# A change to a kernel

A Trainium2 kernel in raw Bass. Each change is traced through the code before it is run; then its result is given, and at the end why.

## The inputs

From the reference program:

~~~python
kernel_name = 'mk_seq_preln_d1_jaxref_r8_9670b2'
~~~

The reference program's inputs, by name, type and shape:

~~~text
L0_attn_x: float32 [16, 256, 128]
L0_attn_Wq: float32 [128, 128]
L0_attn_Wk: float32 [128, 128]
L0_attn_Wv: float32 [128, 128]
L0_attn_Wo: float32 [128, 128]
L0_ffn_Wqkv: float32 [6, 128, 3072]
L0_ffn_q_scale: float32 [6, 64]
L0_ffn_k_scale: float32 [6, 64]
L0_ffn_Wo: float32 [6, 1024, 128]
L0_ffn_ln_g: float32 [6, 128]
L0_ffn_ln_b: float32 [6, 128]
L0_ffn_W1: float32 [6, 128, 682]
L0_ffn_b1: float32 [6, 682]
L0_ffn_W2: float32 [6, 341, 128]
L0_ffn_b2: float32 [6, 128]
~~~

## The kernel

This version passes the check below. Parts that the changes do not touch are left out, as marked.

~~~python
from contextlib import ExitStack
import math
import concourse.bass as bass
from concourse import mybir
F32 = mybir.dt.float32
BF16 = mybir.dt.bfloat16
ALU = mybir.AluOpType
ACT = mybir.ActivationFunctionType
AX = mybir.AxisListType
P = 128
SEQS, SEQ, DIM = 16, 256, 128
TILES = SEQ // P
HA, DA = 16, 8
DEPTH, HEADS, DH = 6, 16, 64
INNER = HEADS * DH
PAIRS = HEADS // 2
WIN = 32
NWIN = P // WIN
FF = int(DIM * 4 * 2 / 3)
FCH = [(c, min(P, FF - c)) for c in range(0, FF, P)]
NF = len(FCH)
QK_SCALE = 8.0
A_SCALE = 1.0 / float(DA) ** 0.5
EPS = 1e-5
NORM_FLOOR = 1e-12
GUESS = 0.5 ** (1.0 / 3.0)
NEWTON = 1.5 / GUESS
TABLE_SET = "natural_log_exp_and_others"
def need(eng, sem, value):
    if isinstance(value, int) and value <= 0:
        return
    eng.wait_ge(sem, value)
def need_apart(eng, idle, sem, value):
    need(eng, sem, value)
    eng.sem_inc(idle, 1)
def build(nc, x_in, wq_t, wk_t, wv_t, wo_t, wqkv, q_scale, k_scale, wo2, ln_g, ln_b, w1, b1, w2, b2,
          c_ident, c_winmask, c_causal, c_headmask, c_rot, out):
    with ExitStack() as ctx:
        def sb(name, shape, dt=F32):
            return ctx.enter_context(nc.sbuf_tensor(name, shape, dt))
        def sem(name):
            return ctx.enter_context(nc.semaphore(name))
        ps = ctx.enter_context(nc.psum_tensor("ps", [P, 8, 512], F32))
        xres = sb("xres", [P, SEQS * TILES, DIM])
        x1 = sb("x1", [P, SEQS * TILES, DIM])
        ident = sb("ident", [P, P])
        ident_h = sb("ident_h", [P, P], BF16)
        wmask_f = sb("wmask_f", [P, 2, 2 * WIN])
        causal_f = sb("causal_f", [P, 2 * P])
        causal = sb("causal", [P, 2 * P], BF16)
# ... lines 51 to 64 left out
        SQ, QH = area1[:, 0, :], area1[:, 1, :]
        AQ = [area1[:, 2, :], sb("AQb", [P, 2048])[:, :]]
# ... lines 67 to 69 left out
        BQ = area2[:, 0:2048]
# ... lines 71 to 74 left out
        KM = area3[:, 0:2048].rearrange("p (b k n) -> p b k n", b=2, k=4)
# ... lines 76 to 79 left out
        qT = area4[:, 0:1024].rearrange("p (c n) -> p c n", c=PAIRS)
        kT = sb("kT", [P, PAIRS, WIN + SEQ])
        BD = sb("BD", [P, TILES, 3, HEADS, WIN])
        xst = sb("xst", [P, TILES, DIM])
# ... lines 84 to 87 left out
        G = sb("G", [P, NF, SEQ])
        H = sb("H", [P, NF, SEQ])
# ... lines 90 to 112 left out
        V = [a.rearrange("p (t n) -> p t n", t=TILES) for a in (area2[:, 2048:4096], area5[:, :])]
# ... lines 114 to 116 left out
        nmx = sb("nmx", [P, 2, HA])
        names = ("d_x d_x2 d_wa d_wap d_rot d_c d_wq d_wk d_wv d_qks d_wo d_ln d_ff d_out i_const i_zero i_pad i_dve i_pool i_sp i_guess i_pe d_id d_wav d_hm "
                 "a_lnc a_lnr a_lnn a_xh a_xt a_xe a_qk a_qe a_ke a_km a_v a_ve a_s a_mx a_e a_t a_te "
                 "a_pv a_oe a_rc a_mu a_td i_slot a_on a_wo a_x1 b_lnc b_lnr b_lnn "
                 "s_x s_st s_xt s_xe s_pq s_pk s_pv s_sqq s_sqk s_rq s_rk s_fl s_lg s_iv s_nw s_hq s_hk "
                 "s_aq s_ak s_bq s_bk s_rot s_tr s_te s_mk s_sc s_mx s_sub s_exp s_sum s_rl s_pn s_T "
                 "s_o s_oe s_ve s_wo s_r1 d_sh s_lnc s_lnr s_lnn s_ln s_xn s_xne s_h s_gl s_g s_y s_xc "
                 "s_tab s_ct s_nq s_nk s_n0 s_half d_wv1 d_bd0 d_bd1")
        S = {n: sem(n) for n in names.split()}
        (d_x, d_x2, d_wa, d_wap, d_rot, d_c, d_wq, d_wk, d_wv, d_qks, d_wo, d_ln, d_ff, d_out, i_const, i_zero, i_pad, i_dve, i_pool, i_sp, i_guess, i_pe, d_id, d_wav, d_hm,
         a_lnc, a_lnr, a_lnn, a_xh, a_xt, a_xe, a_qk, a_qe, a_ke, a_km, a_v, a_ve, a_s, a_mx, a_e, a_t, a_te,
         a_pv, a_oe, a_rc, a_mu, a_td, i_slot, a_on, a_wo, a_x1, b_lnc, b_lnr, b_lnn,
         s_x, s_st, s_xt, s_xe, s_pq, s_pk, s_pv, s_sqq, s_sqk, s_rq, s_rk, s_fl, s_lg, s_iv, s_nw, s_hq, s_hk,
         s_aq, s_ak, s_bq, s_bk, s_rot, s_tr, s_te, s_mk, s_sc, s_mx, s_sub, s_exp, s_sum, s_rl, s_pn, s_T,
         s_o, s_oe, s_ve, s_wo, s_r1, d_sh, s_lnc, s_lnr, s_lnn, s_ln, s_xn, s_xne, s_h, s_gl, s_g, s_y, s_xc,
         s_tab, s_ct, s_nq, s_nk, s_n0, s_half, d_wv1, d_bd0, d_bd1) = [S[n] for n in names.split()]
        cosp = ps[:, 2, 0:SEQ].rearrange("p (t j d) -> p t j d", t=TILES, j=2)
        small = ps[:, 2, SEQ:SEQ + 192].rearrange("p (t a h) -> p t a h", t=TILES, a=3)
        lnp = ps[:, 2, 448:452].rearrange("p (a t) -> p a t", t=TILES)
        TR = [ps[:, 6, :], ps[:, 7, :]]
        N_CONST = 2
        N_WA = 2
        N_FF = 8
        N_BAND = (2 * NWIN - 1, 2 * NWIN)
        d_bd = (d_bd0, d_bd1)
        block = ctx.enter_context(nc.Block())
        def attention_steps(eng, a_step):
            a_step(0, 0, True, False, False)
            a_step(1, 1, True, True, False)
            with eng.Fori(0, SEQS // 2 - 1) as k:
                for odd in range(2):
                    a_step(eng.snap(2 * k + (2 + odd)), odd, True, True, True)
            a_step(SEQS, 0, False, True, True)
        NPAIR = HA // 2
        NBLK = 12
        TURNED = ("00", "10", "01", "11", "12", "20", "02", "30", "31", "32", "21", "22")
        BY_ACT = ("00", "10", "01", "02")
        BY_DVE = ("11", "12", "20", "30", "31", "32", "21", "22")
        SCORE_BANK = {j: 2 * s for j, s in ((7, 0), (0, 1), (1, 2), (2, 0), (3, 1), (4, 2), (5, 1), (6, 2))}
        VALUE_BANK = 0
        TURN = {x: TR[s] for x, s in (("x", 0), ("01", 1), ("qk", 0), ("11", 1), ("12", 0), ("out", 1), ("20", 0), ("02", 1),
                                      ("30", 0), ("31", 1), ("32", 0), ("21", 1), ("22", 0), ("v", 1), ("00", 0), ("10", 1))}
        def pair_heads(j):
            return [(2 * (j % 2) + b, j // 2) for b in range(2)]
        def turned(n, b):
            return NBLK * n + TURNED.index(b) + 1
        def by_act(n, b):
            return len(BY_ACT) * n + BY_ACT.index(b) + 1
        def by_dve(n, b):
            return len(BY_DVE) * n + BY_DVE.index(b) + 1
        def block_home(b):
            k = int(b[0])
            return (P0k[:, k, :, 0:P], P0k[:, k, :, P:SEQ], P1k[:, k, :, :])[int(b[1])]
        def block_seen(b):
            return TURN[b].rearrange("p (h q) -> p h q", h=4)
        UNITS = DEPTH * SEQS
        STATIC = 4
        HOME = {"x": 1, "xn": 7, "h0": 7, "h1": 0, "h2": 3, "y": 3, "out": 6,
                "Q00": 0, "Q01": 1, "Q10": 7, "Q11": 4, "K00": 3, "K01": 0, "K10": 6, "K11": 4,
                "V00": 5, "V01": 0, "V10": 7, "V11": 6,
                "q00": 6, "q01": 6, "q10": 6, "q11": 6, "k00": 0, "k01": 7, "k10": 1, "k11": 1}
        SCORE_HOME = (5, 4)
        VALUE_HOME = ((7, 0), (7, 1))
        PARTS = {"Q": ("00", "01", "10", "11"), "K": ("00", "01", "11", "10"), "V": ("00", "10", "11", "01")}
        TURNS = ("k01", "q01", "k00", "q00", "k10", "q10", "k11", "q11")
        EVICTED = ("k01", "q01", "k00", "q00", "q10", "k10", "k11", "q11")
        MASKED = ("01", "00", "10", "11")
        SUBTRACTED = ("01", "00", "11", "10")
        def home(x):
            return ps[:, HOME[x], :]
        def nth(n, order, x):
            return len(order) * n + order.index(x) + 1
        def upto(n):
            return min(n, UNITS - 1) if isinstance(n, int) else n
        def live(n):
            return [0 <= n - lag < UNITS for lag in range(4)]
        def stack_steps(eng, step, lags):
            for L in range(DEPTH):
                for u in range(STATIC):
                    step(L * SEQS + u, u, u % 2, live(L * SEQS + u), L)
                with eng.Fori(0, (SEQS - 2 - STATIC) // 2) as k:
                    for odd in range(2):
                        step(eng.snap(L * SEQS + 2 * k + (STATIC + odd)), 2 * k + (STATIC + odd), odd, [True] * 4, L)
                for u in (SEQS - 2, SEQS - 1):
                    step(L * SEQS + u, u, u % 2, live(L * SEQS + u), L)
            for u in range(lags):
                step(UNITS + u, u, u % 2, live(UNITS + u), DEPTH)
        def stack_steps_straight(step, lags):
            for n in range(UNITS + lags):
                u = n % SEQS
                step(n, u, u % 2, live(n), n // SEQS)
        def layer_of(u, lag, layer):
            return layer - 1 if isinstance(u, int) and u < lag else layer
        def place(h):
            return (h % 2) * PAIRS + h // 2
        def unit(u, back):
            if isinstance(u, int):
                k = (u - back) % SEQS * TILES
                return slice(k, k + TILES)
            return bass.ds((u - back) * TILES, TILES)
        @block.sync
        def _(sp):
# ... lines 219 to 233 left out
            def load_scales(l):
                sp.dma_start(qks[:, 0, :], q_scale[l].partition_broadcast(P)).then_inc(d_qks, 16)
                sp.dma_start(qks[:, 1, :], k_scale[l].partition_broadcast(P)).then_inc(d_qks, 16)
            def load_wo(l):
                sp.dma_start(Wo[:, :, :], wo2[l].rearrange("(c p) n -> p c n", p=P)).then_inc(d_wo, 16)
            def load_ln(l):
                sp.dma_start(lng[:, :], ln_g[l].unsqueeze(1)).then_inc(d_ln, 16)
                sp.dma_start(lnb[:, :], ln_b[l].unsqueeze(1)).then_inc(d_ln, 16)
            def load_ff(l):
# ... lines 243 to 247 left out
                for half in range(2):
                    sp.dma_start(b1s[:, half, 0:NF - 1],
                                 b1[l][half * FF:half * FF + last[0]].rearrange("(c p) -> p c", p=P),
                                 allow_slow_non_contiguous=True).then_inc(d_ff, 16)
                    sp.dma_start(b1s[0:last[1], half, NF - 1:NF],
                                 b1[l][half * FF + last[0]:(half + 1) * FF].unsqueeze(1)).then_inc(d_ff, 16)
# ... lines 254 to 257 left out
            def band(n, t):
                need_apart(sp, i_sp, s_T, 2 * n + t + 1)
                for w in range(NWIN):
                    rows = slice(32 * w, 32 * w + 32)
                    sp.dma_start(BD[rows, t, w % 2, :, :], PTr[t][rows, 1, :, :]).then_inc(d_bd[t], 16)
                    if w:
                        sp.dma_start(BD[32 * w - 32:32 * w, t, 2 - w % 2, :, :], PTr[t][rows, 0, :, :]).then_inc(d_bd[t], 16)
                if t:
                    sp.dma_start(BD[P - WIN:P, 0, 2, :, :], PTr[t][0:WIN, 0, :, :]).then_inc(d_bd[t], 16)
            def shift(n):
                need_apart(sp, i_sp, s_r1, n + 1)
                c = P - 16
                sp.dma_start(x2s[1:c + 1, :, 2, :], x2s[0:c, :, 1, :]).then_inc(d_sh, 16)
                sp.dma_start(x2s[c + 1:P, :, 2, :], x2s[c:P - 1, :, 1, :]).then_inc(d_sh, 16)
                sp.dma_start(x2s[0:1, 1, 2, :], x2s[P - 1:P, 0, 1, :]).then_inc(d_sh, 16)
# ... lines 273 to 298 left out
        def _(pool):
# ... lines 300 to 316 left out
            def spread_k(n, par):
                need(pool, a_ke, n + 1)
                need(pool, a_s, NPAIR * (n - 1))
                pool.tensor_tensor(KM[:, par, :, :], AkT[:, :].unsqueeze(1).broadcast_to([P, 4, SEQ]),
                                   slotmask[:, :].unsqueeze(2).broadcast_to([P, 4, SEQ]), ALU.mult).then_inc(a_km, 1)
            def a_step(n, par, head, mid, tail):
                if head:
                    spread_k(n, par)
                    if isinstance(n, int) and n == 0:
                        pool.memset(kT[:, :, :], 0.0).then_inc(i_zero, 1)
                        pool.memset(BD[:, :, :, :, :], 0.0).then_inc(i_zero, 1)
            attention_steps(pool, a_step)
            def make_cosines(l):
                pool.wait_ge(d_qks, 32 * l + 32)
                pool.wait_ge(d_rot, 16)
                need(pool, s_ct, l)
                for j in range(2):
                    sc = qks[:, j, :].unsqueeze(1).broadcast_to([P, TILES, DH])
                    pool.tensor_tensor(ctab[:, :, j, :], rot[:, :, 2 * j, :], sc, ALU.mult).then_inc(s_tab, 1)
            def make_sines(l):
                need(pool, s_bq, l * (2 * SEQS * TILES))
                need(pool, s_bk, l * (2 * SEQS * TILES))
                h = DH // 2
                for j in range(2):
                    sc = qks[:, j, :].unsqueeze(1).broadcast_to([P, TILES, DH])
                    pool.tensor_tensor(tab[:, :, j, 0:h], rot[:, :, 2 * j + 1, 0:h], sc[:, :, h:DH],
                                       ALU.mult).then_inc(s_tab, 1)
                    pool.tensor_tensor(tab[:, :, j, h:DH], rot[:, :, 2 * j + 1, h:DH], sc[:, :, 0:h],
                                       ALU.mult).then_inc(s_tab, 1)
                pool.wait_ge(s_tab, 6 * l + 6)
            def stage_x(n, u):
                need(pool, s_xt, n)
                need_apart(pool, i_pool, s_x, n + 1)
                pool.tensor_copy(xst[:, :, :], xres[:, unit(u, 0), :]).then_inc(s_st, 1)
            def keep_x2(n, u, last):
                need_apart(pool, i_pool, s_r1, n + 1)
                x2 = x2s[:, :, 0:2, :].rearrange("p t a e -> p t (a e)")
                if last:
                    whole = x1[:, unit(u, 3), :]
                    pool.tensor_tensor(whole, whole, x2, ALU.add).then_inc(s_xc, 1)
                else:
                    pool.tensor_copy(xres[:, unit(u, 3), :], x2).then_inc(s_xc, 1)
            def sines(n, t, j):
                col = slice(j * INNER, (j + 1) * INNER)
                h = DH // 2
                q4 = QH[:, col].rearrange("p (h d) -> p h d", d=DH)
                b4 = BQ[:, col].rearrange("p (h d) -> p h d", d=DH)
                s4 = tab[:, t, j, :].unsqueeze(1).broadcast_to([P, HEADS, DH])
                need(pool, (s_hq, s_hk)[j], 4 * n + 2 * t + 2)
                need(pool, s_rot, 4 * n + 1 + j if t else 4 * n - j)
                for here, there in ((slice(0, h), slice(h, DH)), (slice(h, DH), slice(0, h))):
                    pool.tensor_tensor(b4[:, :, here], q4[:, :, there], s4[:, :, here], ALU.mult).then_inc((s_bq, s_bk)[j], 1)
            def rotated(n, t, j):
                T = 2 * n + t
                col = slice(j * INNER, (j + 1) * INNER)
                need(pool, (s_bq, s_bk)[j], 2 * T + 2)
                need(pool, (s_aq, s_ak)[j], T + 1)
                pool.tensor_tensor(AQ[t][:, col], AQ[t][:, col], BQ[:, col], ALU.add).then_inc(s_rot, 1)
            def over_norms(n, j):
                a3 = AQ[0][:, j * INNER:(j + 1) * INNER].rearrange("p (h d) -> p h d", d=DH)
                if j:
                    need(pool, s_nw, 8 * n + 4)
                need(pool, s_rot, 4 * n + 1 + j)
                pool.tensor_tensor(a3, a3, inv0[:, j * HEADS:(j + 1) * HEADS].unsqueeze(2).broadcast_to([P, HEADS, DH]),
                                   ALU.mult).then_inc(s_n0, 1)
            def normalise(n, t):
                T = 2 * n + t
                need(pool, s_rl, T + 1)
                p3 = Pr[:, t, :].rearrange("p (h k) -> p h k", h=HEADS)
                pool.tensor_tensor(p3, p3, lsum[:, 1, :].unsqueeze(2).broadcast_to([P, HEADS, 2 * WIN]),
                                   ALU.mult).then_inc(s_pn, 1)
# ... lines 388 to 419 left out
        def _(act):
            act.dma_start(Wa[:, 0, :], wq_t).then_inc(d_wa, 16)
            act.preload_act_table_set(TABLE_SET)
            def load_qkv(l, part, done):
                col = slice(part * INNER, (part + 1) * INNER)
                act.dma_start(Wqkv[:, col], wqkv[l][:, col]).then_inc(done, 16)
            def load_v(l, half, done):
                col = slice(2 * INNER + 512 * half, 2 * INNER + 512 * half + 512)
                act.dma_start(Wqkv[:, col], wqkv[l][:, col]).then_inc(done, 16)
            def rsqrt_guess(n, ready, lsem, m, w):
                need(act, ready, 2 * n + 2)
                act.activation(w[:, 1, :], m[:, :, 1], ACT.Ln, bias=eps_c).then_inc(lsem, 1)
                need(act, lsem, 2 * n + 1)
                act.activation(w[:, 2, :], w[:, 1, :], ACT.Exp, bias=guess_c, scale=-0.5).then_inc(lsem, 1)
            def a_x_evac(n):
                need(act, a_xt, n + 1)
                need(act, a_v, n)
                act.activation(xhT[:, :], TURN["x"][:, 0:SEQ], ACT.Copy).then_inc(a_xe, 1)
            def a_qk_evac(n, par):
                need(act, a_qk, n + 1)
                need(act, a_s, NPAIR * (n - 1))
                act.activation(AqT[:, par, :], TURN["qk"][:, 0:SEQ], ACT.Copy, scale=A_SCALE).then_inc(a_qe, 1)
                need(act, a_km, n)
                act.activation(AkT[:, :], TURN["qk"][:, SEQ:2 * SEQ], ACT.Copy).then_inc(a_ke, 1)
            def a_values(n):
                need(act, a_v, n + 1)
                need(act, a_pv, n)
                act.activation(Vp[:, :, :, 0:DA],
                               TURN["v"][:, 0:SEQ].rearrange("p (t h d) -> p t h d", t=TILES, d=DA), ACT.Copy).then_inc(a_ve, 1)
            def a_exp(n, j):
                need(act, a_mx, NPAIR * n + j + 1)
                for b, (g, k) in enumerate(pair_heads(j)):
                    h, bank = 4 * g + k, SCORE_BANK[j] + b
                    act.activation(E0[:, h, :], ps[:, bank, 0:P], ACT.Exp, bias=nmx[:, 0, h:h + 1])
                    last = act.activation(E1[:, h, :], ps[:, bank, P:P + SEQ], ACT.Exp, bias=nmx[:, 1, h:h + 1])
                last.then_inc(a_e, 1)
            def a_evac(n, b):
                need(act, a_t, turned(n, b))
                act.activation(block_home(b), block_seen(b), ACT.Copy).then_inc(a_te, 1)
# ... lines 459 to 500 left out
            def x_evac(n, par):
                h = DIM // 2
                need(act, s_xt, n + 1)
                act.activation(xsT[0:h, par, 0:SEQ], home("x")[0:h, 0:SEQ], ACT.Copy)
                act.activation(xsT[h:DIM, par, 1:SEQ + 1], home("x")[h:DIM, 0:SEQ], ACT.Copy).then_inc(s_xe, 1)
            def exps(n, t):
                need(act, s_sub, 4 * n + 2 * t + 2)
                act.activation(Pr[:, t, :], Pr[:, t, :], ACT.Exp).then_inc(s_exp, 1)
            def gelus(n, c):
                m = FCH[c][1]
                need(act, s_h, 3 * n + c + 1)
                act.activation(G[0:m, c, :], home(f"h{c}")[0:m, SEQ:2 * SEQ], ACT.Gelu,
                               bias=b1s[0:m, 1, c:c + 1]).then_inc(s_gl, 1)
# ... lines 514 to 528 left out
            def squares(n, t, j):
                col = slice(j * INNER, (j + 1) * INNER)
                need(act, (s_hq, s_hk)[j], 4 * n + 2 * t + 2)
                act.activation(SQ[:, col], QH[:, col], ACT.Square).then_inc((s_sqq, s_sqk)[j], 1)
            def norm_guess(n, t):
                T = 2 * n + t
                need(act, s_fl, T + 1)
                act.activation(ss[:, 2, :], ss[:, 1, :], ACT.Ln).then_inc(s_lg, 1)
                need(act, s_lg, T + 1)
                act.activation(ss[:, 3 + t, :], ss[:, 2, :], ACT.Exp, bias=guess_c, scale=-0.5).then_inc(s_iv, 1)
            def v_evac(n, part, par):
                t, h = int(part[0]), int(part[1])
                need(act, s_pv, nth(n, PARTS["V"], part))
                act.activation(V[par][:, t, 512 * h:512 * h + 512], home("V" + part), ACT.Copy).then_inc(s_ve, 1)
            def turn_evac(n, x):
                t, g = int(x[1]), int(x[2])
                tr = home(x).rearrange("p (c n) -> p c n", c=4)
                need(act, s_tr, nth(n, TURNS, x))
                if x[0] == "k":
                    at = slice(WIN + P * t, WIN + P * t + P)
                    act.activation(kT[:, 4 * g:4 * g + 4, at], tr, ACT.Copy).then_inc(s_te, 1)
                else:
                    if x == "q10":
                        need(act, s_sc, 2 * n + 1)
                    act.activation(qT[:, 4 * g:4 * g + 4, :], tr, ACT.Copy).then_inc(s_te, 1)
            def put_mask(n, t, g):
                if t == 0 and g:
                    need(act, s_sub, nth(n - 1, SUBTRACTED, "11"))
                elif t == 0:
                    need(act, s_ve, nth(n, PARTS["V"], "00"))
                elif g == 0:
                    need(act, s_sub, nth(n, SUBTRACTED, "00"))
                else:
                    need(act, s_hk, nth(upto(n + 1), PARTS["K"], "11"))
                act.activation(ps[:, SCORE_HOME[g], :].rearrange("p (h k) -> p h k", k=2 * WIN),
                               wmask_f[:, t, :].unsqueeze(1).broadcast_to([P, HEADS // 2, 2 * WIN]), ACT.Copy).then_inc(s_mk, 1)
            def o_evac(n, g, b):
                need(act, s_o, 2 * n + g + 1)
                c = 4 * g + 2 * b
                act.activation(oT[:, c:c + 2, :], ps[:, VALUE_HOME[g][b], :].rearrange("p (c n) -> p c n", c=2),
                               ACT.Copy).then_inc(s_oe, 1)
            def xn_evac(n, layer):
                need(act, s_xn, n + 1)
                act.wait_ge(d_ln, 32 * (layer + 1))
                act.activation(xnT[:, :], home("xn")[:, 0:SEQ], ACT.Identity, bias=lnb[:, :], scale=lng[:, :]).then_inc(s_xne, 1)
            def step(n, u, par, live, layer):
                now, one, two, three = live
                more = isinstance(u, int) and u == SEQS - 1 and layer < DEPTH - 1
                swap = isinstance(u, int) and u == 0 and 0 < layer < DEPTH
# ... lines 578 to 614 left out
                    turn_evac(n - 1, "q10")
                    turn_evac(n - 1, "k10")
                if now:
                    keep_raw(n, 0, "10")
                if three:
                    gelus(n - 3, 2)
                if now:
                    keep_raw(n, 0, "11")
                    if more:
                        load_qkv(layer + 1, 0, d_wq)
                if three:
                    act.preload_act_table_set(TABLE_SET)
                if one:
                    exps(n - 1, 0)
                    turn_evac(n - 1, "k11")
                if two:
                    o_evac(n - 2, 0, 0)
                if one:
                    turn_evac(n - 1, "q11")
                if now:
                    keep_raw(n, 1, "11")
                if one:
                    put_mask(n - 1, 1, 0)
                    put_mask(n - 1, 1, 1)
                if now:
                    norm_guess(n, 0)
                    keep_raw(n, 1, "10")
                    if more:
                        load_qkv(layer + 1, 1, d_wk)
                if two:
                    o_evac(n - 2, 0, 1)
                    o_evac(n - 2, 1, 0)
                    o_evac(n - 2, 1, 1)
                if now:
                    squares(n, 1, 1)
                    squares(n, 1, 0)
                if one:
                    exps(n - 1, 1)
                if now:
                    put_mask(n, 0, 1)
                if one:
                    v_evac(n - 1, "01", 1 - par)
                    if swap:
                        load_v(layer, 1, d_wv1)
                if now:
                    turn_evac(n, "k01")
# ... lines 661 to 664 left out
        def _(dve):
            def moments(n, chain, src, st, m):
                for t in range(TILES):
                    last = dve.bn_stats(st[:, t, :], src[:, t, :])
                last.then_inc(chain, 1)
                need_apart(dve, i_dve, chain, 2 * n + 1)
                for t in range(TILES):
                    last = dve.bn_aggr(m[:, t, :], st[:, t, :])
                last.then_inc(chain, 1)
            def newton(n, rsem, nsem, m, w):
                need(dve, rsem, 2 * n + 2)
                z, sq, y = w[:, 2, :], w[:, 3, :], w[:, 4, :]
                dve.tensor_tensor(sq, z, z, ALU.mult).then_inc(nsem, 1)
                dve.wait_ge(nsem, 3 * n + 1)
                dve.scalar_tensor_tensor(sq, m[:, :, 1], EPS, sq, ALU.add, ALU.mult).then_inc(nsem, 1)
                dve.wait_ge(nsem, 3 * n + 2)
                dve.scalar_tensor_tensor(y, sq, NEWTON, z, ALU.subtract, ALU.mult, reverse0=True).then_inc(nsem, 1)
                dve.wait_ge(nsem, 3 * n + 3)
            def normalised(n, dst, src, rsem, nsem, done, m, w):
                newton(n, rsem, nsem, m, w)
                for t in range(TILES):
                    last = dve.tensor_scalar(dst[:, t, :], src[:, t, :], m[:, t, 0:1], w[:, 4, t:t + 1],
                                             ALU.subtract, ALU.mult)
                last.then_inc(done, 1)
            dve.wait_ge(d_x, 16)
            def tiles_of(n):
                return slice(n * TILES, n * TILES + TILES) if isinstance(n, int) else bass.ds(n * TILES, TILES)
            def a_norm(n):
                need(dve, a_xt, n)
                normalised(n, xh, xres[:, tiles_of(n), :], a_lnr, a_lnn, a_xh, mv, lw)
            def a_max(n, j):
                bank, (g, k) = SCORE_BANK[j], pair_heads(j)[0]
                hs = slice(4 * g + k, 4 * g + k + 5, 4)
                need(dve, a_s, NPAIR * n + j + 1)
                dve.tensor_reduce(nmx[:, 0, hs], ps[:, bank:bank + 2, 0:P], AX.X, ALU.max, negate=True)
                dve.tensor_reduce(nmx[:, 1, hs], ps[:, bank:bank + 2, P:P + SEQ], AX.X, ALU.max, negate=True).then_inc(a_mx, 1)
            def a_evac(n, b):
                need(dve, a_t, turned(n, b))
                dve.tensor_copy(block_home(b), block_seen(b)).then_inc(a_td, 1)
            def a_gather(n):
                need(dve, a_pv, n + 1)
                both = ps[:, VALUE_BANK:VALUE_BANK + 2, :].rearrange("p a q -> p (a q)")
                dve.transpose(AoT, both).then_inc(a_oe, 1)
            def a_divide(n):
                need(dve, a_oe, n + 1)
                o3 = AoT.rearrange("p (b r) -> p b r", r=32)
                dve.reciprocal(Arl[:, :], o3[:, :, DA]).then_inc(a_rc, 1)
                need(dve, a_rc, n + 1)
                heads = o3[:, :, 0:DA]
                dve.tensor_tensor(heads, heads, Arl[:, :].unsqueeze(2).broadcast_to([P, 32, DA]), ALU.mult).then_inc(a_mu, 1)
                need(dve, a_mu, n + 1)
                dve.transpose(AoN[:, :, :].rearrange("p c q -> p (c q)"), AoT).then_inc(a_on, 1)
            def a_residual(n):
                un = tiles_of(n)
                need(dve, a_wo, n + 1)
                dve.tensor_tensor(x1[:, un, :], TURN["out"][:, 0:SEQ].rearrange("p (t e) -> p t e", t=TILES), xres[:, un, :],
                                  ALU.add).then_inc(a_x1, 1)
                need_apart(dve, i_dve, a_x1, n + 1)
                moments(n, b_lnc, x1[:, un, :], statsb, mvb)
            def x1_norm(n):
                normalised(n, xres[:, tiles_of(n), :], x1[:, tiles_of(n), :], b_lnr, b_lnn, s_x, mvb, lwb)
# ... lines 726 to 770 left out
            def row_max(n, t, g):
                need(dve, s_sc, 2 * n + t + 1)
                dve.tensor_reduce(mx[:, 8 * g:8 * g + 8], s3[g], AX.X, ALU.max).then_inc(s_mx, 1)
            def less_max(n, t, g):
                need(dve, s_mx, nth(n, SUBTRACTED, f"{t}{g}"))
                if t == 0 and g:
                    need(dve, s_T, 2 * n - 1)
                dve.tensor_tensor(Pr[:, t, 512 * g:512 * g + 512].rearrange("p (h k) -> p h k", k=2 * WIN), s3[g],
                                  mx[:, 8 * g:8 * g + 8].unsqueeze(2).broadcast_to([P, HEADS // 2, 2 * WIN]),
                                  ALU.subtract).then_inc(s_sub, 1)
            def soft_sum(n, t):
                T = 2 * n + t
                need(dve, s_exp, T + 1)
                dve.tensor_reduce(lsum[:, 0, :], Pr[:, t, :].rearrange("p (h k) -> p h k", h=HEADS), AX.X, ALU.add).then_inc(s_sum, 1)
                need(dve, s_sum, T + 1)
                need(dve, s_pn, T)
                dve.reciprocal(lsum[:, 1, :], lsum[:, 0, :]).then_inc(s_rl, 1)
            def turn(n, t):
                T = 2 * n + t
                need(dve, s_pn, T + 1)
                dve.transpose(PTr[t][:, :, :, :].rearrange("p b h i -> p h b i"), Pr[:, t, :]).then_inc(s_T, 1)
            def gated(n, c):
                m = FCH[c][1]
                need(dve, s_gl, 3 * n + c + 1)
                dve.scalar_tensor_tensor(H[0:m, c, :], home(f"h{c}")[0:m, 0:SEQ], b1s[0:m, 0, c:c + 1],
                                         G[0:m, c, :], ALU.add, ALU.mult).then_inc(s_g, 1)
            def sum_q(n, t):
                T = 2 * n + t
                need(dve, s_sqq, T + 1)
                dve.tensor_reduce(ss[:, 0, 0:HEADS], SQ[:, 0:INNER].rearrange("p (h d) -> p h d", d=DH), AX.X, ALU.add).then_inc(s_rq, 1)
            def sum_k(n, t):
                T = 2 * n + t
                need(dve, s_sqk, T + 1)
                dve.tensor_reduce(ss[:, 0, HEADS:], SQ[:, INNER:].rearrange("p (h d) -> p h d", d=DH), AX.X, ALU.add).then_inc(s_rk, 1)
            def floor_norms(n, t):
                T = 2 * n + t
                need(dve, s_rq, T + 1)
                need(dve, s_rk, T + 1)
                dve.tensor_scalar(ss[:, 1, :], ss[:, 0, :], NORM_FLOOR * NORM_FLOOR, None, ALU.max, ALU.max,
                                  accum_out=junk[:, :]).then_inc(s_fl, 1)
                dve.tensor_scalar(small[:, t, 0, :], ss[:, 0, :], NORM_FLOOR * NORM_FLOOR, None, ALU.max).then_inc(s_nw, 1)
            def inverse_norms(n, t):
                T = 2 * n + t
# ... lines 814 to 820 left out
                dve.wait_ge(s_nw, 4 * T + 3)
                dve.scalar_tensor_tensor(y, w, NEWTON, z, ALU.subtract, ALU.mult, reverse0=True).then_inc(s_nw, 1)
            def load_cosines(l):
                dve.wait_ge(s_tab, 6 * l + 2)
                dve.tensor_copy(cosp, ctab[:, :, :, :]).then_inc(s_ct, 1)
                dve.wait_ge(s_ct, l + 1)
            def cosines(n, t, j):
                col = slice(j * INNER, (j + 1) * INNER)
                need(dve, (s_hq, s_hk)[j], 4 * n + 2 * t + 2)
                if t and j == 0:
                    need(dve, s_tr, nth(n - 1, TURNS, "q11"))
                dve.tensor_tensor(AQ[t][:, col].rearrange("p (h d) -> p h d", d=DH),
                                  QH[:, col].rearrange("p (h d) -> p h d", d=DH),
                                  cosp[:, t, j, :].unsqueeze(1).broadcast_to([P, HEADS, DH]),
                                  ALU.mult).then_inc((s_aq, s_ak)[j], 1)
            def over_norms(n, j):
                a3 = AQ[1][:, j * INNER:(j + 1) * INNER].rearrange("p (h d) -> p h d", d=DH)
                need(dve, s_nw, 8 * n + 8)
                need(dve, s_rot, 4 * n + 4 - j)
                dve.tensor_tensor(a3, a3, small[:, 1, 2, j * HEADS:(j + 1) * HEADS].unsqueeze(2).broadcast_to([P, HEADS, DH]),
                                  ALU.mult).then_inc((s_nq, s_nk)[j], 1)
            def residual2(n, u, last):
                need(dve, s_y, n + 1)
                need(dve, s_xc, n + 1)
                xr = (x1 if last else xres)[:, unit(u, 3), :]
                dve.tensor_tensor(xr, home("y")[:, 0:SEQ].rearrange("p (t e) -> p t e", t=TILES), xr, ALU.add).then_inc(s_x, 1)
            def residual1(n, u):
                need(dve, s_wo, n + 1)
                need(dve, s_xc, n)
                dve.tensor_tensor(x2s[:, :, 0:2, :].rearrange("p t a e -> p t (a e)"),
                                  home("out")[:, 0:SEQ].rearrange("p (t e) -> p t e", t=TILES),
                                  xres[:, unit(u, 2), :], ALU.add).then_inc(s_r1, 1)
            def shifted(t):
                return x2s[:, t, 0:3:2, :]
# ... lines 855 to 866 left out
            def ln_roots(n):
                v, y, z = lnp[:, 0, :], lnp[:, 1, :], lw[:, 2, :]
                need(dve, s_lnn, 4 * n + 1)
                need(dve, s_lnr, 2 * n + 2)
                dve.tensor_tensor(v, v, z, ALU.mult).then_inc(s_lnn, 1)
                dve.wait_ge(s_lnn, 4 * n + 2)
                dve.tensor_tensor(v, v, z, ALU.mult).then_inc(s_lnn, 1)
                dve.wait_ge(s_lnn, 4 * n + 3)
                dve.scalar_tensor_tensor(y, v, NEWTON, z, ALU.subtract, ALU.mult, reverse0=True).then_inc(s_lnn, 1)
            def layer_norm(n):
                y = lnp[:, 1, :]
                dve.wait_ge(s_lnn, 4 * n + 4)
                for t in range(TILES):
                    last = dve.scalar_tensor_tensor(xn[:, t, :].rearrange("p (a e) -> p a e", a=2), shifted(t), mv[:, t, 0:1],
                                                    y[:, t:t + 1].unsqueeze(2).broadcast_to([P, 2, DIM // 2]),
                                                    ALU.subtract, ALU.mult)
                last.then_inc(s_ln, 1)
# ... lines 884 to 950 left out
        def _(pe):
            mm, tp = pe.matmul, pe.transpose
            def a_turn(n, mid):
                need(pe, a_xh, n + 1)
                if mid:
                    need(pe, a_te, by_act(n - 1, "00"))
                for t in range(TILES):
                    last = tp(TURN["x"][:, t * P:(t + 1) * P], xh[:, t, :], ident[:, :])
                last.then_inc(a_xt, 1)
            def a_project(n):
                need(pe, a_xe, n + 1)
                if isinstance(n, int) and n == 0:
                    pe.wait_ge(d_wa, 16 * N_WA)
                for i in range(2):
                    last = mm(TURN["qk"][:, i * SEQ:(i + 1) * SEQ], Wa[:, i, :], xhT[:, :], start=True, stop=True)
                last.then_inc(a_qk, 1)
            def a_project_v(n, mid):
                if isinstance(n, int) and n == 0:
                    pe.wait_ge(d_wav, 16)
                if mid:
                    need(pe, a_td, by_dve(n - 1, "21"))
                for t in range(TILES):
                    last = mm(TURN["v"][:, t * P:(t + 1) * P], xhT[:, t * P:(t + 1) * P], Wa[:, 2, :], start=True, stop=True)
                last.then_inc(a_v, 1)
# ... lines 975 to 987 left out
            def a_turned(n, b):
                for g in range(4):
                    h = 4 * g + int(b[0])
                    src = (E0[:, h, :], E1[:, h, 0:P], E1[:, h, P:SEQ])[int(b[1])]
                    last = tp(TURN[b][:, g * P:(g + 1) * P], src, ident[:, :])
                last.then_inc(a_t, 1)
# ... lines 994 to 1008 left out
            def a_output(n):
                pe.wait_ge(d_wap, 64)
                need(pe, a_on, n + 1)
                for t in range(TILES):
                    for c in range(4):
                        last = mm(TURN["out"][:, t * P:(t + 1) * P], AoN[:, c, t * P:(t + 1) * P], Wap[:, c, :],
                                  start=(c == 0), stop=(c == 3))
                last.then_inc(a_wo, 1)
# ... lines 1017 to 1094 left out
            def turn_x(n):
                need(pe, s_st, n + 1)
                for t in range(TILES):
                    last = tp(home("x")[:, t * P:(t + 1) * P], xst[:, t, :], ident[:, :])
                last.then_inc(s_xt, 1)
            def turn_xn(n):
                need(pe, s_ln, n + 1)
                need(pe, s_ve, nth(upto(n + 2), PARTS["V"], "10"))
                for t in range(TILES):
                    last = tp(home("xn")[:, t * P:(t + 1) * P], xn[:, t, :], ident[:, :])
                last.then_inc(s_xn, 1)
            def hidden(n, c):
                if c == 0:
                    need(pe, s_xne, n + 1)
                elif c == 1:
                    need(pe, s_hk, nth(upto(n + 3), PARTS["K"], "01"))
                    if isinstance(n, int):
                        need(pe, s_ve, nth(upto(n + 1), PARTS["V"], "01"))
                else:
                    need(pe, s_hk, nth(upto(n + 3), PARTS["K"], "00"))
                    if isinstance(n, int):
                        need(pe, s_x, SEQS + n)
                f0, m = FCH[c]
                for half in range(2):
                    last = mm(home(f"h{c}")[0:m, half * SEQ:(half + 1) * SEQ],
                              W1[:, half * FF + f0:half * FF + f0 + m], xnT[:, :], start=True, stop=True)
                last.then_inc(s_h, 1)
            def project(n, kind, part, par):
                t, h = int(part[0]), int(part[1])
                at, done = (("Q", s_pq), ("K", s_pk), ("V", s_pv))[("Q", "K", "V").index(kind)]
                w0 = ("Q", "K", "V").index(kind) * INNER + 512 * h
                mm(home(kind + part), xsT[:, par, t * P:(t + 1) * P], Wqkv[:, w0:w0 + 512],
                   start=True, stop=True).then_inc(done, 1)
            def values(n, g, s, par):
                for t in range(TILES):
                    for pp in range(2):
                        for k in range(2):
                            for r in range(2):
                                b = r ^ s
                                c = 4 * g + 2 * b + pp
                                h = 2 * c + k
                                keys = slice(2 * WIN * r, 2 * WIN * (r + 1))
                                wide = 2 if t and r else 3
                                q0 = SEQ * pp + P * t + 2 * WIN * r
                                last = mm(ps[DH * k:DH * k + DH, VALUE_HOME[g][b], q0:q0 + WIN * wide],
                                          V[par][keys, t, h * DH:(h + 1) * DH], BD[keys, t, 0:wide, place(h), :],
                                          start=(s == 0 and t == 0 and pp == 0), stop=(s == 1), skip_group_check=True)
                last.then_inc(s_o if s else s_half, 1)
            def output(n, t, g):
                for c in range(4 * g, 4 * g + 4):
                    last = mm(home("out")[:, t * P:(t + 1) * P], oT[:, c, t * P:(t + 1) * P], Wo[:, c, :],
                              start=(t == 0 and c == 0), stop=(c == PAIRS - 1), skip_group_check=True)
                if t and g:
                    last.then_inc(s_wo, 1)
            def turn(n, x):
                j, t, g = "qk".index(x[0]), int(x[1]), int(x[2])
                for c in range(4):
                    at = j * INNER + g * 512 + c * P
                    last = tp(home(x)[:, c * P:(c + 1) * P], AQ[t][:, at:at + P], ident[:, :])
                last.then_inc(s_tr, 1)
            def scores(n, t):
                need_apart(pe, i_pe, s_mk, 4 * n + 2 * t + 2)
                if isinstance(n, int):
                    need_apart(pe, i_pe, s_te, nth(n, EVICTED, "q11" if t else "q00"))
                for c in range(PAIRS):
                    for w in range(NWIN):
                        k0 = P * t + WIN * w
                        for k in range(2):
                            half = slice(DH * k, DH * k + DH)
                            last = mm(ps[32 * w:32 * w + 32, SCORE_HOME[k], 2 * WIN * c:2 * WIN * (c + 1)],
                                      qT[half, c, 32 * w:32 * w + 32], kT[half, c, k0:k0 + 2 * WIN],
                                      start=False, stop=True, skip_group_check=True)
                last.then_inc(s_sc, 1)
            def feed_out(n):
                need(pe, s_g, 3 * n + 3)
                for t in range(TILES):
                    for c, (_, m) in enumerate(FCH):
                        k = m + (c == NF - 1)
                        last = mm(home("y")[:, t * P:(t + 1) * P], H[0:k, c, t * P:(t + 1) * P], W2[0:k, c, :],
                                  start=(c == 0), stop=(c == NF - 1))
                last.then_inc(s_y, 1)
            def step(n, u, par, live, layer):
                now, one, two, three = live
                old = 1 - par
                static = isinstance(u, int)
                first = static and u == 0
                begin = isinstance(n, int) and n == 0
                loaded = 16 * (layer + 1)
                if begin:
                    pe.wait_ge(a_oe, SEQS)
                if now:
                    turn_x(n)
                if one:
                    if static and u == 1:
                        pe.wait_ge(d_wv, loaded)
                    project(n - 1, "V", "00", old)
                    if static and u == 1:
                        pe.wait_ge(d_wv1, loaded)
                    need(pe, s_te, nth(n - 1, EVICTED, "k01"))
                    project(n - 1, "V", "10", old)
                if now:
                    if first:
                        pe.wait_ge(d_wq, loaded)
                    need(pe, s_te, nth(n - 1, EVICTED, "k00"))
                    need(pe, s_xe, n + 1)
                    project(n, "Q", "00", par)
                if one:
                    need(pe, s_te, nth(n - 1, EVICTED, "q01"))
                    turn(n - 1, "q00")
                if now:
                    project(n, "Q", "01", par)
                    if begin:
                        a_output(SEQS - 1)
                    if first:
                        pe.wait_ge(d_wk, loaded)
                    need(pe, s_x, SEQS + n - 3)
                    project(n, "K", "00", par)
                if one:
                    need(pe, s_te, nth(n - 1, EVICTED, "q00"))
                    project(n - 1, "V", "11", old)
                if now:
                    need(pe, s_hq, nth(n, PARTS["Q"], "00"))
                    project(n, "K", "01", par)
                if three:
                    turn_xn(n - 3)
# ... lines 1220 to 1225 left out
                if one:
                    need(pe, s_nk, n)
                    if static:
                        need(pe, s_hq, nth(upto(n), PARTS["Q"], "01"))
                    turn(n - 1, "k10")
                if three:
                    hidden(n - 3, 1)
                    hidden(n - 3, 2)
                if one:
                    need(pe, s_nq, n)
                    need(pe, s_ve, nth(n - 1, PARTS["V"], "11"))
                    turn(n - 1, "q10")
                if now:
                    need(pe, s_g, 3 * (n - 3) + 1)
                    if static:
                        need(pe, s_ve, nth(n - 1, PARTS["V"], "10"))
                    if begin:
                        pe.wait_ge(a_x1, SEQS)
                    project(n, "Q", "10", par)
                    need(pe, s_sub, nth(n - 1, SUBTRACTED, "01"))
                    project(n, "Q", "11", par)
                if one:
                    need(pe, s_te, nth(n - 1, EVICTED, "k10"))
                    turn(n - 1, "k11")
                if two:
                    need_apart(pe, i_pe, d_bd0, 16 * N_BAND[0] * (n - 1))
                    need_apart(pe, i_pe, d_bd1, 16 * N_BAND[1] * (n - 1))
                    need_apart(pe, i_pe, s_hq, nth(upto(n), PARTS["Q"], "10"))
                    need_apart(pe, i_pe, s_g, 3 * (n - 3) + 2)
                    values(n - 2, 0, 0, par)
                if now:
                    need(pe, s_hq, nth(n, PARTS["Q"], "11"))
                    project(n, "K", "11", par)
                if one:
                    need(pe, s_te, nth(n - 1, EVICTED, "q10"))
                    turn(n - 1, "q11")
                if two:
                    need_apart(pe, i_pe, s_half, 2 * (n - 2) + 1)
                    values(n - 2, 0, 1, par)
                if three:
                    feed_out(n - 3)
                if two:
                    need_apart(pe, i_pe, s_te, nth(upto(n - 1), EVICTED, "k11"))
                    need_apart(pe, i_pe, s_oe, 4 * (n - 2) + 1)
                    values(n - 2, 1, 0, par)
                if now:
                    need(pe, s_te, nth(n - 1, EVICTED, "q11"))
                    project(n, "K", "10", par)
                if two:
                    need_apart(pe, i_pe, s_half, 2 * (n - 2) + 2)
                    values(n - 2, 1, 1, par)
                if one:
                    scores(n - 1, 1)
                if two:
                    if static and u == 2:
                        pe.wait_ge(d_wo, 16 * (layer + 1))
                    need(pe, s_oe, 4 * (n - 2) + 2)
                    need(pe, s_hk, nth(upto(n), PARTS["K"], "10"))
                    output(n - 2, 0, 0)
                    output(n - 2, 1, 0)
                    need(pe, s_oe, 4 * (n - 2) + 4)
                    output(n - 2, 0, 1)
                    output(n - 2, 1, 1)
                if one:
                    project(n - 1, "V", "01", old)
                if now:
                    need(pe, s_n0, 2 * n + 1)
                    turn(n, "k01")
                    need(pe, s_n0, 2 * n + 2)
                    need(pe, s_r1, n - 1)
                    if static:
                        need(pe, s_hk, nth(n, PARTS["K"], "10"))
                    turn(n, "q01")
                    need(pe, s_ve, nth(n - 1, PARTS["V"], "01"))
                    turn(n, "k00")
            stack_steps_straight(step, 3)
def constants():
    import numpy as np
    f = np.float32
    low = f(-3.0e38)
    i = np.arange(P)
    win = np.zeros((P, 2, 2 * WIN), f)
    c = np.arange(2 * WIN)[None, :]
    r = (i % WIN)[:, None]
    hidden = (r < c - WIN) | (r > c)
    win[:, 0] = np.where(hidden | ((i[:, None] < WIN) & (c < WIN)), low, f(0))
    win[:, 1] = np.where(hidden, low, f(0))
    causal = np.zeros((P, 2 * P), f)
# ... lines 1314 to 1319 left out
    base = (half + f(0.4 * DH)) / f(1.4 * DH)
    scale = base[None, :] ** ((t - f(SEQ // 2)) / f(WIN // 2))[:, None]
    cos, sin = np.cos(freqs), np.sin(freqs)
    tabs = np.stack([np.concatenate([cos * scale, cos * scale], 1) * f(QK_SCALE),
# ... lines 1324 to 1328 left out
def kernel(**inputs):
# ... lines 1330 to 1334 left out
    def give(name, a):
        a = _np.ascontiguousarray(a)
        arrays[name] = a
        args.append(nc.dram_tensor(name, a.shape, mybir.dt.from_np(a.dtype), kind="ExternalInput").ap())
# ... lines 1339 to 1345 left out
    args.append(nc.dram_tensor("out_0", (SEQS, SEQ, DIM), F32, kind="ExternalOutput").ap())
# ... lines 1347 to 1350 left out
~~~

## The check

Each version is built for the chip and then run in the instruction-level simulator with its race detector on. The run must end, and the outputs must be finite and agree with the reference within bounds. A version can fail by a data race, a semaphore race, a deadlock, NaN or inf, wrong values, a read of memory that it has not written, or a refusal by the build. The simulator fills memory that was never written with NaN and refuses most reads of bytes that still belong to an earlier tile.

## Change 1, to the kernel above

~~~diff
--- before.py
+++ after.py
@@ -30,6 +30,9 @@
     if isinstance(value, int) and value <= 0:
         return
     eng.wait_ge(sem, value)
+def fill(eng, count):
+    for _ in range(count):
+        eng.nop(nofuse=True)
 def need_apart(eng, idle, sem, value):
     need(eng, sem, value)
     eng.sem_inc(idle, 1)
@@ -176,7 +179,7 @@
                 "V00": 5, "V01": 0, "V10": 7, "V11": 6,
                 "q00": 6, "q01": 6, "q10": 6, "q11": 6, "k00": 0, "k01": 7, "k10": 1, "k11": 1}
         SCORE_HOME = (5, 4)
-        VALUE_HOME = ((7, 0), (7, 1))
+        VALUE_HOME = ((7, 0), (2, 1))
         PARTS = {"Q": ("00", "01", "10", "11"), "K": ("00", "01", "11", "10"), "V": ("00", "10", "11", "01")}
         TURNS = ("k01", "q01", "k00", "q00", "k10", "q10", "k11", "q11")
         EVICTED = ("k01", "q01", "k00", "q00", "q10", "k10", "k11", "q11")
@@ -627,8 +630,6 @@
                 if one:
                     exps(n - 1, 0)
                     turn_evac(n - 1, "k11")
-                if two:
-                    o_evac(n - 2, 0, 0)
                 if one:
                     turn_evac(n - 1, "q11")
                 if now:
@@ -642,6 +643,7 @@
                     if more:
                         load_qkv(layer + 1, 1, d_wk)
                 if two:
+                    o_evac(n - 2, 0, 0)
                     o_evac(n - 2, 0, 1)
                     o_evac(n - 2, 1, 0)
                     o_evac(n - 2, 1, 1)
@@ -1125,21 +1127,25 @@
                 w0 = ("Q", "K", "V").index(kind) * INNER + 512 * h
                 mm(home(kind + part), xsT[:, par, t * P:(t + 1) * P], Wqkv[:, w0:w0 + 512],
                    start=True, stop=True).then_inc(done, 1)
-            def values(n, g, s, par):
-                for t in range(TILES):
-                    for pp in range(2):
-                        for k in range(2):
-                            for r in range(2):
-                                b = r ^ s
-                                c = 4 * g + 2 * b + pp
-                                h = 2 * c + k
-                                keys = slice(2 * WIN * r, 2 * WIN * (r + 1))
-                                wide = 2 if t and r else 3
-                                q0 = SEQ * pp + P * t + 2 * WIN * r
-                                last = mm(ps[DH * k:DH * k + DH, VALUE_HOME[g][b], q0:q0 + WIN * wide],
-                                          V[par][keys, t, h * DH:(h + 1) * DH], BD[keys, t, 0:wide, place(h), :],
-                                          start=(s == 0 and t == 0 and pp == 0), stop=(s == 1), skip_group_check=True)
-                last.then_inc(s_o if s else s_half, 1)
+            def values(n, s, par):
+                for g in range(2):
+                    for t in range(TILES):
+                        for pp in range(2):
+                            for k in range(2):
+                                for r in range(2):
+                                    b = r ^ s
+                                    c = 4 * g + 2 * b + pp
+                                    h = 2 * c + k
+                                    keys = slice(2 * WIN * r, 2 * WIN * (r + 1))
+                                    wide = 2 if t and r else 3
+                                    q0 = SEQ * pp + P * t + 2 * WIN * r
+                                    last = mm(ps[DH * k:DH * k + DH, VALUE_HOME[g][b], q0:q0 + WIN * wide],
+                                              V[par][keys, t, h * DH:(h + 1) * DH], BD[keys, t, 0:wide, place(h), :],
+                                              start=(s == 0 and t == 0 and pp == 0), stop=(s == 1), skip_group_check=True)
+                    if s:
+                        last.then_inc(s_o, 1)
+                if not s:
+                    last.then_inc(s_half, 1)
             def output(n, t, g):
                 for c in range(4 * g, 4 * g + 4):
                     last = mm(home("out")[:, t * P:(t + 1) * P], oT[:, c, t * P:(t + 1) * P], Wo[:, c, :],
@@ -1181,7 +1187,10 @@
                 begin = isinstance(n, int) and n == 0
                 loaded = 16 * (layer + 1)
                 if begin:
+                    fill(pe, 84)
                     pe.wait_ge(a_oe, SEQS)
+                elif n > STATIC:
+                    fill(pe, 3 if (n - 1) % SEQS in (0, 1, 3) else 4)
                 if now:
                     turn_x(n)
                 if one:
@@ -1247,33 +1256,28 @@
                 if one:
                     need(pe, s_te, nth(n - 1, EVICTED, "k10"))
                     turn(n - 1, "k11")
+                if now:
+                    need(pe, s_hq, nth(n, PARTS["Q"], "11"))
+                    project(n, "K", "11", par)
+                if one:
+                    need(pe, s_te, nth(n - 1, EVICTED, "q10"))
+                    turn(n - 1, "q11")
                 if two:
                     need_apart(pe, i_pe, d_bd0, 16 * N_BAND[0] * (n - 1))
                     need_apart(pe, i_pe, d_bd1, 16 * N_BAND[1] * (n - 1))
                     need_apart(pe, i_pe, s_hq, nth(upto(n), PARTS["Q"], "10"))
                     need_apart(pe, i_pe, s_g, 3 * (n - 3) + 2)
-                    values(n - 2, 0, 0, par)
-                if now:
-                    need(pe, s_hq, nth(n, PARTS["Q"], "11"))
-                    project(n, "K", "11", par)
-                if one:
-                    need(pe, s_te, nth(n - 1, EVICTED, "q10"))
-                    turn(n - 1, "q11")
-                if two:
-                    need_apart(pe, i_pe, s_half, 2 * (n - 2) + 1)
-                    values(n - 2, 0, 1, par)
+                    need_apart(pe, i_pe, s_te, nth(upto(n - 1), EVICTED, "k11"))
+                    need_apart(pe, i_pe, s_oe, 4 * (n - 2))
+                    values(n - 2, 0, par)
                 if three:
                     feed_out(n - 3)
-                if two:
-                    need_apart(pe, i_pe, s_te, nth(upto(n - 1), EVICTED, "k11"))
-                    need_apart(pe, i_pe, s_oe, 4 * (n - 2) + 1)
-                    values(n - 2, 1, 0, par)
                 if now:
                     need(pe, s_te, nth(n - 1, EVICTED, "q11"))
                     project(n, "K", "10", par)
                 if two:
-                    need_apart(pe, i_pe, s_half, 2 * (n - 2) + 2)
-                    values(n - 2, 1, 1, par)
+                    need_apart(pe, i_pe, s_half, n - 1)
+                    values(n - 2, 1, par)
                 if one:
                     scores(n - 1, 1)
                 if two:
~~~

### Trace

1. The hunks, in order.
   - `fill` is added: `eng.nop(nofuse=True)` repeated `count` times.
   - `VALUE_HOME` goes from `((7, 0), (7, 1))` to `((7, 0), (2, 1))`, so group 1, b=0 moves from PSUM bank 7 to bank 2.
   - ACT `step`: `o_evac(n - 2, 0, 0)` moves down beside the other three evictions.
   - PE `values` loses parameter `g` and loops over both groups. `s_half` now rises once per unit, while `s_o` still rises twice.
   - PE `step` gains `fill` calls.
   - PE `step`: "K11" and turn "q11" move ahead of the value products. The waits on `s_oe` and `s_half` get new numbers.

2. `fill`. The calls are `fill(pe, 84)` when `begin`, and 3 or 4 NOPs for `n > STATIC`. PE runs `stack_steps_straight`, where `n` comes from `range(UNITS + lags)`, so the comparison and the modulo are on Python integers. The NOPs touch no memory and no semaphore. A sequencer NOP signals no completion of the array, but nothing here uses it as a signal. This hunk is closed.

3. `s_half` and `s_o` counts. For unit 0 (step n=2), `values(0, 0, par)` ends with one increment, so `s_half` = 1, and the wait is `n - 1` = 1. At step n=3 the wait is 2 and the increments total 2. At step 97 the wait is 96, for unit 95, with 96 increments. `s_o` gets two per unit, and `o_evac` waits `2 * n + g + 1`, giving 1 and 2 for unit 0. The sole increment of `s_half` rides the last g=1 matmul, and matmuls complete in program order, so it also covers g=0. The counts agree.

4. `s_oe` and the ACT order: could there be a cycle? The wait before `values(n - 2, 0, par)` is `4 * (n - 2)`: 0 at n=2 (skipped by `need`, value <= 0) and 4 at n=3, which unit 0's four evictions supply. ACT evicts after `turn_evac(n - 1, "q11")`, the two `put_mask(n - 1, 1, ·)` and `norm_guess(n, 0)`. The PE suppliers "q11" and "K11" now precede the products. "K10" waits on the "q11" eviction, which precedes `o_evac` on ACT, and `keep_raw(n, 1, "10")` is supplied by Q10 or K10, both issued before `values(n - 2, 1, par)`. No cycle shows in the printed lines; the bodies of `keep_raw` and part of `step` are left out.

5. Operands of the merged products. Bank 7 for g=0 b=0, bank 0 for g=0 b=1, bank 2 for g=1 b=0, bank 1 for g=1 b=1. Each has a start for `s == 0 and t == 0 and pp == 0` in its own bank and quadrant halves; both k halves get one. For s=0, r=0 goes to b=0 and r=1 to b=1, so different key rows go to different banks, and s=1 swaps them after `s_half`. That keeps row tiles apart as before. The tile shapes are unchanged.

6. Who owns bank 2? `HOME` has no entry of 2: its values are 0, 1, 3, 4, 5, 6, 7. `SCORE_HOME` is (5, 4). The other users are views:
   - `cosp = ps[:, 2, 0:SEQ]`, columns 0 to 255
   - `small = ps[:, 2, SEQ:SEQ + 192]`, columns 256 to 447
   - `lnp = ps[:, 2, 448:452]`

   The diff leaves these three lines as they are.

7. What do the new products write there? `q0 = SEQ * pp + P * t + 2 * WIN * r`. For g=1, s=0, r=0 the target is b=0, bank 2. With pp=0, t=0 the columns are 0 to 95; with t=1, 128 to 223. With pp=1 they are 256 to 351 and 384 to 479. In s=1, r=1 gives 64 to 159, 192 to 255, 320 to 415 and 448 to 511. Both k halves cover partitions 0 to 127. So all 512 columns of bank 2 are written for each unit.

8. Are `cosp` and `small` live then? `load_cosines(l)` copies `ctab` to `cosp` and bumps `s_ct` to `l + 1`, a per-layer count. `cosines(n, t, j)` reads `cosp[:, t, j, :]` for every unit and both tiles. `floor_norms` writes `small[:, t, 0, :]`, and DVE `over_norms` reads `small[:, 1, 2, ...]`. The table must therefore survive units 0 to 15 of a layer, yet step n=2 overwrites it during unit 2 of layer 0.

9. Is the first bank 2 write ordered against the DVE accesses of unit 2? Before `values(0, 0, par)` PE has waited at n=2 on:
   - `d_bd0` and `d_bd1`
   - `s_hq` at 4*2+3 (Q10), and at 4*2+4 for "K11"
   - `s_te` for "k11" and "q10" of unit 1
   - `s_nq` and `s_nk` at 2, which follow `over_norms(1, j)`
   - `s_sub` for "01" of unit 1

   The `s_g` value 3 * (-1) + 2 is negative and skipped.
   `cosines(2, 0, 0)` waits only `s_hq` >= 10 and announces `s_aq`; PE has no printed wait on `s_aq`. One chain back to PE runs through Pool `rotated`, `s_rot`, Pool `over_norms` and `s_n0`, awaited at `need(pe, s_n0, 2 * n + 1)`, which comes after both value passes.

10. Does another wait close it? `floor_norms(2, 0)` writes `small` and reports through `s_fl` and `s_nw`. `s_fl` is read by ACT `norm_guess(n, 0)`, which stands before `o_evac` but after `turn_evac(n - 1, "k11")` and "q11", the last evictions PE needs before `values(n - 2, 0, par)`. Hence `floor_norms(2, 0)` is not ordered before the matmul by a printed wait. In the other direction, `cosines(2, 0, 0)` waits on nothing that `values(0, 0, par)` increments. On the printed lines `floor_norms(2, 0)` and the matmul are unordered both ways.

11. Bank rule. The Trainium skill, in "PSUM — Partial Sum Buffer", says any two of TensorE, ScalarE and VectorE touching one bank and quadrant at once raise a collision even on disjoint columns, so DVE use of `small` or `cosp` beside the matmul into bank 2 conflicts whichever columns meet. The same bytes overlap here as well.

12. Consequence beyond timing. `cosines(3, 0, 0)` at the next unit would read value sums in place of cosines, since `cosp` is reloaded only per layer. Finite wrong numbers would follow on any schedule that got that far.

13. Weighing. Semaphore counts, NOPs and the eviction order hold on the printed lines. The fault is the choice of bank 2, which still carries `cosp`, `small` and `lnp`. The detector would meet the unordered PE write and DVE access at unit 2 of layer 0, before any output comparison; wrong values are the second outcome, should the left-out DVE order hide the race. Forecast: a data race in PSUM bank 2.

Verdict before the run: it fails with a data race (chance of passing: 4 in 100).

### Result

The version failed with a data race.

~~~text
PsumBankConflict: PSUM bank conflict (core 0): PE WRITE(ps) and the earlier DVE READ(ps) both use PSUM bank 2, partitions 0-31, and nothing orders them: the earlier instruction is DVE instruction #818 and engine PE is only synchronized with DVE instructions through #815.
Prior Instruction I-11471 : DVE TensorTensor wait:S[s_tr]>=16 out=[dt.float32@AQb_set:[[2048, 128], [1, 1024]]] in=[dt.float32@area1_set+2048:[[6144, 128], [1, 1024]], dt.float32@ps_set+1152:[[4096, 128], [0, 16], [1, 64]]] op=AluOpType.mult  update:S[s_aq]++1
Current Instruction I-18922 :  PE Matmult out=[dt.float32@ps_set+1024:[[4096, 64], [1, 96]]] in=[dt.float32@BD_set+128:[[3072, 64], [512, 3], [1, 32]], dt.float32@area2_set+2560:[[4096, 64], [1, 64]]] start_tensor_calc=True stop_tensor_calc=False tile_size=(64, 64) tile_position=(0, 0) 
~~~

## Trying a fix

Steps 8 and 9 found it: DVE #818, with `s_tr` >= 16, is `cosines(2, 1, 0)` reading `cosp` at `ps_set+1152`; PE's value matmul at 1024 is ordered only through #815. Repair: move `cosp`, `small` and `lnp` out of bank 2, since the merge needs four banks.

~~~diff
--- before.py
+++ after.py
@@ -134,7 +134,8 @@
          s_o, s_oe, s_ve, s_wo, s_r1, d_sh, s_lnc, s_lnr, s_lnn, s_ln, s_xn, s_xne, s_h, s_gl, s_g, s_y, s_xc,
          s_tab, s_ct, s_nq, s_nk, s_n0, s_half, d_wv1, d_bd0, d_bd1) = [S[n] for n in names.split()]
-        cosp = ps[:, 2, 0:SEQ].rearrange("p (t j d) -> p t j d", t=TILES, j=2)
-        small = ps[:, 2, SEQ:SEQ + 192].rearrange("p (t a h) -> p t a h", t=TILES, a=3)
-        lnp = ps[:, 2, 448:452].rearrange("p (a t) -> p a t", t=TILES)
+        norm_side = sb("norm_side", [P, 196])
+        cosp = causal_f[:, :].rearrange("p (t j d) -> p t j d", t=TILES, j=2)
+        small = norm_side[:, 0:192].rearrange("p (t a h) -> p t a h", t=TILES, a=3)
+        lnp = norm_side[:, 192:196].rearrange("p (a t) -> p a t", t=TILES)
         TR = [ps[:, 6, :], ps[:, 7, :]]
         N_CONST = 2
~~~

In the stack bank 2 is then left to the value products and their evictions, ordered by `s_o` and `s_oe`. The 256 floats of `causal_f` hold `cosp`; the mask is likely spent once the attention scores, which also used bank 2, are done. The other views need 784 new SBUF bytes per partition. The main risks are that space and a left-out late use of `causal_f`; both look smaller than the chance of success. Chance of passing: 77 in 100.

The patched version passed the check.

The run confirms that the patched version passes in the simulator; it was not run on a chip. The patch cures the fault and keeps the merged products and the other hunks of the change. It gives up 784 SBUF bytes per partition and the PSUM place of the tables. That `causal_f` is free by then was a guess at left-out lines, which the passing run bears out.

## Why change 1 failed

The deciding rule is the message's bank conflict, which the Trainium skill's page "PSUM — Partial Sum Buffer" matches: two engines must not meet in one bank and quadrant, even on disjoint columns.

Before the change `VALUE_HOME` named only banks 7, 0 and 1, which kept the products away from the tables.

A chip could go wrong too: where the two accesses overlap in time, the page reports `PSUM_COLLISION` with mostly wrong read data. By the code the products also overwrite `cosp`, which `load_cosines` fills once per layer (not run).

The trace in hindsight. The forecast was right, and by the true cause. The three views listed in step 6, with steps 7 to 9, decided it.

Step 10 is false in "the last evictions PE needs before `values(n - 2, 0, par)`", said of "k11" and "q11". PE needs "k11" there, `s_te` >= 15 at n=2; "q11", 16, is first awaited before K10.

Steps 9 and 10 worked on `cosines(2, 0, ·)`; the message names t=1, j=0. Whether the t=0 reads are ordered rests on the left-out DVE `step`.

Step 6 is also false in "The other users are views": `SCORE_BANK` gives bank 2 to j = 0, 3 and 5, and `a_max` and `a_exp` read it there. That use belongs to the attention steps before the stack, and the reported conflict does not rest on it.

The result settles step 13's doubt that left-out DVE order might hide the race. The overwritten table of step 12 was not run; the patched version lacks it, since `cosp` no longer lies in bank 2.

To carry over. When a matmul output moves to another PSUM bank, search every use of that bank, not only the home table, and check that each engine's access in the same quadrant is ordered with the matmul, even on disjoint columns.
